# A change to a kernel

A Trainium2 kernel in Tile. Each change is traced through the code before it is run; then its result is given, and at the end why.

## The inputs

The reference program's inputs, by name, type and shape:

~~~text
L0_attn_x: float32 [2, 1024, 256]
L0_attn_Wq: float32 [256, 256]
L0_attn_Wk: float32 [256, 256]
L0_attn_Wv: float32 [256, 256]
L0_attn_Wo: float32 [256, 256]
L0_ffn_w_gate_up: float32 [2048, 256]
L0_ffn_w_down: float32 [256, 1024]
L1_attn_Wq: float32 [2048, 256]
L1_attn_Wk: float32 [512, 256]
L1_attn_Wv: float32 [512, 256]
L1_attn_Wo: float32 [256, 2048]
L1_attn_Wkc: float32 [32, 128]
L1_attn_Wgslc: float32 [16, 256]
L1_attn_Wgswa: float32 [16, 256]
L1_ffn_w_gate: float32 [1024, 256]
L1_ffn_w_up: float32 [1024, 256]
L1_ffn_w_down: float32 [256, 1024]
L2_attn_W_in: float32 [256, 4640]
L2_attn_b_in: float32 [4640]
L2_attn_conv_w: float32 [2560, 4]
L2_attn_conv_b: float32 [2560]
L2_attn_A_log: float32 [32]
L2_attn_D_param: float32 [32]
L2_attn_dt_bias: float32 [32]
L2_attn_norm_w: float32 [2048]
L2_attn_W_out: float32 [2048, 256]
L2_attn_b_out: float32 [256]
L2_attn_mup_vector: float32 [4640]
L2_ffn_w1: float32 [704, 256]
L2_ffn_w2: float32 [704, 256]
L2_ffn_w3: float32 [256, 704]
L3_attn_Ws: float32 [256, 32]
L3_attn_Wa: float32 [256, 32]
L3_attn_Wo: float32 [256, 256]
L3_attn_bo: float32 [256]
L3_ffn_router_w: float32 [256, 16]
L3_ffn_W1: float32 [16, 256, 512]
L3_ffn_W2: float32 [16, 512, 256]
~~~

## The kernel

This version passes the check below. Parts that the changes do not touch are left out, as marked.

~~~python
import math
from contextlib import ExitStack
import concourse.bass as bass
import concourse.tile as tile
from concourse import mybir
from concourse._compat import with_exitstack
F32, I32, U32 = mybir.dt.float32, mybir.dt.int32, mybir.dt.uint32
AF = mybir.ActivationFunctionType
ALU = mybir.AluOpType
AX = mybir.AxisListType
PSUM = bass.MemoryType.PSUM
P = 128
B, T, D = 2, 1024, 256
NT = B * T // P
NB = B * T // 512
TPB = 4
QT = T // P
NSLOT = 47
# ... lines 19 to 25 stand in the diff
    V, S, G, PE = nc.vector, nc.scalar, nc.gpsimd, nc.tensor
    keep = ctx.enter_context(tc.tile_pool(name="keep", bufs=1))
    ring = ctx.enter_context(tc.tile_pool(name="ring", bufs=7))
    dram = ctx.enter_context(tc.tile_pool(name="dram", bufs=1, space=bass.MemoryType.DRAM))
    def load(dst, src):
        nc.sync.dma_start(out=dst, in_=src)
    def slot(name):
        return ring.tile([P, 2048], F32, tag="w", name=name)
    def part(t, at, k, m):
        return t[:, at : at + k * m].rearrange("p (k m) -> p k m", k=k)
    def rows(src):
        return src.rearrange("(k p) m -> p k m", p=P)
    def kept(name, shape):
        return keep.tile(shape, F32, tag=name, name=name)
    cst = kept("cst", [P, C_COLS])
    load(cst, a["cst"])
    ident = cst[:, C_ID : C_ID + P]
    negmask = cst[:, C_NEG : C_NEG + P]
    gt = cst[:, C_GT : C_GT + P]
    le = cst[:, C_LE : C_LE + P]
    ones = cst[:, C_ONE : C_ONE + P]
    sel = cst[:, C_SEL : C_SEL + 135]
    xs = []
    xsrc = a["x"].rearrange("b (i p) d -> (b i) p d", p=P)
    for i in range(NT):
# ... lines 51 to 58 stand in the diff
        xns, xnT = [], []
        for blk in range(NB):
            mv = pool.tile([P, TPB, 2], F32, tag="mv", name=f"mv{layer}_{blk}", bufs=2)
            for t in range(TPB):
                st = pool.tile([P, 6], F32, tag="st", name=f"st{layer}_{blk}_{t}", bufs=2)
                V.bn_stats(st, xs[blk * TPB + t])
                V.bn_aggr(mv[:, t, :], st)
            sd = pool.tile([P, TPB], F32, tag="sd", name=f"sd{layer}_{blk}", bufs=2)
            S.activation(sd, mv[:, :, 1], AF.Sqrt, bias=eps_t)
            rs = pool.tile([P, TPB], F32, tag="rs", name=f"rs{layer}_{blk}", bufs=2)
            V.reciprocal(rs, sd)
            for t in range(TPB):
                i = blk * TPB + t
                xn = pool.tile([P, D], F32, tag="xn", name=f"xn{layer}_{i}", bufs=xn_bufs)
                V.tensor_scalar(
                    xn, xs[i], mv[:, t, 0:1], rs[:, t : t + 1], op0=ALU.subtract, op1=ALU.mult
                )
                xns.append(xn)
            xt = keep.tile([P, 2, 512], F32, tag=f"xnT{blk}", name=f"xnT{layer}_{blk}")
            for k in range(2):
                pt = psum.tile([P, TPB, P], F32, tag="A", name=f"ln_ps{layer}_{blk}_{k}")
                for t in range(TPB):
                    PE.transpose(pt[:, t, :], xns[blk * TPB + t][:, k * P : (k + 1) * P], ident)
                S.copy(xt[:, k, :], pt.rearrange("p t q -> p (t q)"))
            xnT.append(xt)
        return xns, xnT
    def tok(xnT, i, k):
        return xnT[i // TPB][:, k, (i % TPB) * P : (i % TPB + 1) * P]
    def mm(out_, lhsT, rhs, first, last):
        PE.matmul(out_, lhsT=lhsT, rhs=rhs, start=first, stop=last)
    def add_to_x(i, ps):
        V.tensor_tensor(xs[i], ps, xs[i], ALU.add)
    def psum_pool(name):
        return tc.tile_pool(name=name, bufs=2, space=PSUM, reuse_waits="tile")
    def work_pool(name):
        return tc.tile_pool(name=name, bufs=2, reuse_waits="tile")
    turn = [0]
    def evacuate(dst, src):
        turn[0] += 1
        if turn[0] % 2:
            S.copy(dst, src)
        else:
            V.tensor_copy(dst, src)
    def softmax(pool, sc, n, pr, total, name):
        V.tensor_tensor(sc[:, n - P : n], sc[:, n - P : n], negmask, ALU.add)
        nmax = pool.tile([P, 1], F32, tag="nmax", name=f"nmax{name}", bufs=4)
        V.tensor_reduce(nmax, sc[:, :n], axis=AX.X, op=ALU.max, negate=True)
        S.activation(pr, sc[:, :n], AF.Exp, bias=nmax, accum_out=total)
    def ffn(pool, psum, xnT, layer, nh, gate_w, up_w, down_w, func):
        for blk in range(NB):
            hs = []
            for h, n in enumerate(nh):
                gp = psum.tile([P, 512], F32, tag="A", name=f"g{layer}_{blk}_{h}")
                up = psum.tile([P, 512], F32, tag="S", name=f"u{layer}_{blk}_{h}")
# ... lines 113 to 121 left out
            for t in range(TPB):
                op = psum.tile([P, D], F32, tag="O", name=f"d{layer}_{blk}_{t}")
                for h, n in enumerate(nh):
                    mm(op, hs[h][:n, t * P : (t + 1) * P], down_w(h), h == 0, h == len(nh) - 1)
                add_to_x(blk * TPB + t, op)
    def load_swiglu(gu_src, down_src, layer):
        gu = [slot(f"gu{layer}_{k}") for k in range(2)]
        for k in range(2):
            load(gu[k], gu_src[k * P : (k + 1) * P, :])
        dn = part(slot(f"dn{layer}"), 0, 8, D)
        load(dn, rows(down_src))
        return gu, dn
    w0a, w0b = slot("w0a"), slot("w0b")
    wq0, wk0, wv0 = (part(w0a, 512 * n, 2, D) for n in range(3))
    wo0 = part(w0b, 0, 4, D)
    load(wq0, rows(a["L0_wq"]))
    load(wk0, rows(a["L0_wk"]))
# ... lines 139 to 148 left out
        _, xnT = norm(pool, psum, 0, 5)
    with work_pool("l0") as pool, tc.tile_pool(
        name="l0_ps", bufs=1, space=PSUM, reuse_waits="tile"
    ) as psum:
        tabs = pool.tile([P, 2, T], F32, tag="tabs", name="tabs0", bufs=1)
        load(tabs, a["L0_rope"])
        load(wv0, rows(a["L0_wv"]))
        gu0, dn0 = load_swiglu(a["L0_gu"], a["L0_dn"], 0)
        load(wo0, rows(a["L0_wo"]))
        dnf = dn0.rearrange("p h d -> p (h d)")
        S.activation(dnf, dnf, AF.Copy, scale=0.5)
        turned = [
            [dram.tile([2 * P, T], F32, tag=f"{what}{b}", name=f"{what}{b}") for what in ("qd", "kd")]
            for b in range(B)
        ]
        nms = [pool.tile([P, 4, 4, 32], F32, tag=f"nm{n}", name=f"nm0_{n}", bufs=1) for n in range(2)]
        for nm in nms:
            G.memset(nm, 0.0)
        acc = psum.tile([P, 2, 256], F32, tag="O", name="acc0")
        def banks(of, n_, name):
            return [of.tile([P, 512], F32, tag=f"{name}{n}", name=f"{name}{n}") for n in range(n_)]
# ... lines 170 to 175 left out
        def bank():
            free.append(free.pop(0))
            return free[-1]
        def rotary(b, w_, c):
# ... lines 180 to 188 left out
            V.tensor_tensor(rot, ps, tabs[:, 0, cols].unsqueeze(1).to_broadcast([P, 2, 256]), ALU.mult)
# ... lines 190 to 193 left out
            G.tensor_tensor(rot, rot, t2, ALU.add)
            load(turned[b][w_].rearrange("(n p) t -> p n t", n=2)[:, :, cols], rot)
        qk, os_, vs = {}, {}, {}
        def fetch(b, g):
            both = []
            for w_ in range(2):
                t_ = pool.tile([P, T], F32, tag="qk", name=f"qk{b}_{g}_{w_}", bufs=8)
                G.memset(t_, float(w_))
                for j in range(4):
                    load(t_[32 * j + 1 : 32 * j + 17, :], turned[b][w_].rearrange("(r h) t -> h r t", h=16)[4 * g + j])
                both.append(t_)
            qk[b, g] = both
        def values(b, j):
# ... lines 207 to 210 left out
            for t in range(2):
                v = pool.tile([P, 16 * 17 + 15], F32, tag="v", name=f"v0_{b}_{2 * j + t}", bufs=10)
                G.memset(v, 1.0)
# ... lines 214 to 218 left out
        def maxima(mx, b, g, qt, c, w):
# ... lines 220 to 224 left out
            if c + w == n:
                V.tensor_tensor(
                    mx[:, :, w - P : w], mx[:, :, w - P : w],
                    negmask.unsqueeze(1).to_broadcast([P, 4, P]), ALU.add,
                )
            dst = nms[g % 2][:, qt % 4, :, 0:1]
            if c == 0:
                V.tensor_reduce(dst, mx[:, :, :w], axis=AX.X, op=ALU.max, negate=True)
            else:
                m2 = pool.tile([P, 4, 1], F32, tag="m2", name=f"m2{b}{g}{qt}{c}", bufs=4)
                V.tensor_reduce(m2, mx[:, :, :w], axis=AX.X, op=ALU.max, negate=True)
                V.tensor_tensor(dst, dst, m2, ALU.min)
        def take_off(mx, b, g, h):
# ... lines 238 to 241 left out
            V.tensor_tensor(q[:, cols], mx[:, 0, :], q[:, cols], ALU.add)
        def scores(sc, b, pair, jp, qc, kb):
# ... lines 244 to 253 left out
            if kb >= 2 * qc:
                pm = pT.rearrange("p j g q -> p (j g) q")[:, :, :P]
                G.affine_select(
# ... lines 257 to 276 left out
        def divide(b, pair, jp, h):
# ... lines 278 to 285 left out
            G.tensor_copy(rx, rc.unsqueeze(2).to_broadcast([P, 16, 32]))
            def back():
# ... lines 288 to 292 left out
            return back
        def project(b, pair, qt):
            i = b * QT + qt
            yp = bank()[:, :D]
# ... lines 297 to 300 left out
        def hidden(blk, h):
# ... lines 302 to 309 left out
            V.scalar_tensor_tensor(th, th, 1.0, ps[:, 0], op0=ALU.add, op1=ALU.mult)
# ... lines 311 to 313 left out
        def down(blk, t):
            op = bank()[:, :D]
# ... lines 316 to 322 left out
        begun, soon, later = [], [], []
# ... lines 324 to 330 left out
        def fill(us):
            owed[0] += us
            while owed[0] > 0 and (begun or soon or later):
                cost, work = (begun or soon or later).pop(0)
# ... lines 335 to 350 left out
        pairs = [(b, pair) for b in range(B) for pair in range(2)]
# ... lines 352 to 365 left out
        def round_(n, mx, sc):
# ... lines 367 to 387 left out
            if waiting[0]:
                b, pair, jp, qc, kb, _ = waiting[0]
                keep_sums(b, pair, jp, qc, kb)
                if kb == 2 * qc + 1 and qc % 2:
                    def division(b=b, pair=pair, jp=jp, h=qc // 2):
                        back = divide(b, pair, jp, h)
                        soon.insert(0, (0.45, back))
                    soon.append((1.2, division))
                    if jp == 1:
                        for qt in range(4 * (qc // 2), 4 * (qc // 2) + 4):
                            soon.append((0.85, lambda b=b, pair=pair, qt=qt: project(b, pair, qt)))
                if (b, pair, jp, qc) == (0, 1, 1, 3) and kb % 2:
                    soon.insert(0, (1.7, lambda j=kb // 2: values(1, j)))
            waiting[0] = now
        def phase(name):
            return tc.tile_pool(name=name, bufs=1, space=PSUM, reuse_waits="tile")
        with phase("l0_open") as some:
            free[1:] = banks(some, 6, "open")
            opening()
            free[:] = [m0]
        with phase("l0_max") as xp:
            mx = xp.tile([P, 4, 512], F32, tag="X", name="mx0")
            with phase("l0_lead") as some:
                free[1:] = banks(some, 2, "lead")
                for n in range(LEAD):
                    round_(n, mx, None)
                while begun:
                    fill(1.7)
                free[:] = [m0]
            with phase("l0_sc") as yp:
                sc = yp.tile([P, 2, 2, 256], F32, tag="Y", name="sc0")
                for n in range(LEAD, len(second_pass) + LEAD + 1):
                    round_(n, mx, sc)
        while begun or soon or later:
            fill(10.0)
    tc.no_sync_barrier()
    w1q = [slot(f"w1q{k}") for k in range(2)]
    w1kv = slot("w1kv")
    w1o = [part(slot(f"w1o{k}"), 0, 8, D) for k in range(2)]
    for k in range(2):
        load(w1q[k], a["L1_wq"][k * P : (k + 1) * P, :])
    w1k, w1v = part(w1kv, 0, 2, 512), part(w1kv, 1024, 2, 512)
    load(w1k, rows(a["L1_wk"]))
    load(w1v, rows(a["L1_wv"]))
    for k in range(2):
        load(w1o[k], rows(a["L1_wo"][k * 1024 : (k + 1) * 1024, :]))
# ... lines 434 to 444 stand in the diff
    with work_pool("l1") as pool, tc.tile_pool(
        name="l1_ps", bufs=1, space=PSUM, reuse_waits="tile"
    ) as psum:
        tabs = pool.tile([P, 2, T], F32, tag="tabs", name="tabs1", bufs=1)
        load(tabs, a["L1_rope"])
        gu1, dn1 = load_swiglu(a["L1_gu"], a["L1_dn"], 1)
        def pe(out_, lhsT, rhs, first, last):
            tc.keep_in_program_order(PE.matmul(out_, lhsT=lhsT, rhs=rhs, start=first, stop=last))
        def pe_t(out_, in_):
            tc.keep_in_program_order(PE.transpose(out_, in_, ident))
        m1 = psum.tile([P, 512], F32, tag="M", name="m1")
        free = [m1]
        def bank():
            free.append(free.pop(0))
            return free[-1]
        gate = pool.tile([P, NT, 16], F32, tag="gate", name="gate1", bufs=1)
        def gates1():
            gp = bank().rearrange("p (i c) -> p i c", i=NT)
            for i in range(NT):
                for k in range(2):
                    pe(gp[:, i], tok(xnT, i, k), w1g[:, k, :], k == 0, k == 1)
            sg = pool.tile([P, NT, 32], F32, tag="t2", name="sg1")
            S.activation(sg, gp, AF.Sigmoid)
            V.tensor_tensor(gate, sg[:, :, :16], sg[:, :, 16:], ALU.add)
        def rope(dst, ps, cols, name):
            V.tensor_tensor(dst, ps, tabs[:, 0, cols], ALU.mult)
            t2 = pool.tile([P, 512], F32, tag="t2", name=f"t2{name}")
            V.tensor_tensor(t2[0:64], ps[64:128], tabs[64:128, 1, cols], ALU.mult)
            V.tensor_tensor(t2[64:128], ps[0:64], tabs[0:64, 1, cols], ALU.mult)
            G.tensor_tensor(dst, dst, t2, ALU.add)
        groups = [(b, g) for b in range(B) for g in range(4)]
        kTs, qTs, vgs = {}, {}, {}
        def key(b, g, h):
            if (b, g) not in kTs:
                kTs[b, g] = pool.tile([P, T], F32, tag="k1", name=f"kT1_{b}_{g}")
            cols = slice(h * 512, (h + 1) * 512)
            kp = bank()
            for k in range(2):
                pe(kp, w1k[:, k, g * P : (g + 1) * P], xnT[2 * b + h][:, k, :], k == 0, k == 1)
            rope(kTs[b, g][:, cols], kp, cols, f"k{b}_{g}_{h}")
        def query(b, g, j, h):
# ... lines 486 to 507 left out
        def phase(name):
            return tc.tile_pool(name=name, bufs=1, space=PSUM, reuse_waits="tile")
# ... lines 510 to 515 left out
        with phase("l1_main") as main:
            def scores(b, g, qt, j):
# ... lines 518 to 520 left out
                sc = main.tile([P, T], F32, tag="S", name=f"sc{nm}", bufs=2)
# ... lines 522 to 530 left out
                G.tensor_scalar(
# ... lines 532 to 535 left out
            def outputs(b, g, qt, prs):
# ... lines 537 to 539 left out
                    tp = main.tile([P, 4, P], F32, tag="T", name=f"tp{nm}_{kb}", bufs=2)
# ... lines 541 to 558 left out
                def project(oT):
                    yp = bank()[:, :D]
# ... lines 561 to 572 left out
            def unit(make):
                nonlocal owed, since
                for _, work in early.pop(u, []):
# ... lines 576 to 582 left out
                if fills and owed > 0 and since > 2.2:
                    cost, work = fills.pop(0)
# ... lines 585 to 587 left out
                for _, work in late.pop(u, []):
                    work()
                return pr
            for n, (b, g) in enumerate(groups):
# ... lines 592 to 610 left out
                while due and due[-1] in fills:
                    fills.pop(0)[1]()
# ... lines 613 to 620 left out
    w2o = [part(slot(f"w2o{k}"), 0, 8, D) for k in range(2)]
    for k in range(2):
        load(w2x[k], a["L2_win"][k * P : (k + 1) * P, 2048:4096])
    load(w2r, rows(a["L2_win"][:, 4096:4640]))
    for k in range(2):
        load(w2z[k], a["L2_win"][k * P : (k + 1) * P, 0:2048])
    for k in range(2):
        load(w2o[k], rows(a["L2_wout"][k * 1024 : (k + 1) * 1024, :]))
    pf = rest2[:, 0 : 172]
    load(pf, a["L2_pf"])
# ... lines 631 to 633 left out
    load(pd, a["L2_ph"].partition_broadcast(P))
    bo2 = rest2[:, 172 : 428]
    load(bo2, a["L2_bout"].partition_broadcast(P))
    nwD = rest2[:, 428 : 460]
    load(nwD, a["L2_nwD"])
# ... lines 639 to 642 left out
        _, xnT = norm(pool, psum, 2, 5)
    with work_pool("l2") as pool, tc.tile_pool(
        name="l2_ps", bufs=2, space=PSUM, reuse_waits="tile"
    ) as psum:
# ... lines 647 to 652 left out
        V.tensor_tensor(tap3[:, 1], tap3[:, 1], cb, ALU.add)
# ... lines 654 to 656 left out
        for i in range(NT):
            G.tensor_tensor(xs[i], xs[i], bo2, ALU.add)
# ... lines 659 to 675 left out
        def tokens(blk):
# ... lines 677 to 680 left out
        def steps2(blk):
            xb, cols = tokens(blk)
# ... lines 683 to 687 left out
            def heads(row):
                return pd[:, row, :].unsqueeze(1).to_broadcast([P, 2, 32])
            u = small("u", blk)
            with tc.high_priority():
                V.tensor_tensor(u, dp, heads(0), ALU.add)
            V.tensor_tensor(u, u, heads(1), ALU.mult)
            V.tensor_tensor(u, u, heads(2), ALU.add)
# ... lines 695 to 705 left out
            for c in (15, 13, 11, 9, 7, 5, 3):
                V.scalar_tensor_tensor(s, s, 1.0 / c, w, op0=ALU.add, op1=ALU.mult)
            V.scalar_tensor_tensor(s, s, 1.0, z, op0=ALU.add, op1=ALU.mult)
            V.tensor_scalar_mul(s, s, 2.0)
            dt = small("dt", blk, bufs=2)
            V.scalar_tensor_tensor(
                dt.rearrange("p t h -> p (t h)"), uf, 0.0, s, op0=ALU.max, op1=ALU.add
            )
            dA = small("dA", blk, bufs=2)
            V.tensor_tensor(dA, dt, negA.unsqueeze(1).to_broadcast([P, 2, 32]), ALU.mult)
            V.tensor_scalar_max(dA, dA, NEG)
            dts[blk] = dt, dA
        def project(blk, f):
            xb, cols = tokens(blk)
# ... lines 720 to 735 left out
            if blk % PB == 0:
                G.memset(xp[:, :, 0:3], 0.0)
            else:
                G.tensor_copy(xp[:, :, 0:3], hist[:, f : f + 2, :])
# ... lines 740 to 749 left out
            G.tensor_copy(hist[:, f : f + 2, :], xp[:, :, 256:259])
            for n in range(2):
                for k in range(3):
                    c = 4 * (f + n) + k
                    V.scalar_tensor_tensor(
                        dst[:, n] if k == 2 else pp[:, n], xp[:, n, k : k + 256], cw[:, c : c + 1],
                        pp[:, n], op0=ALU.mult, op1=ALU.add,
# ... lines 757 to 761 left out
        def prepare(blk, t, hs, fill, now):
# ... lines 763 to 769 left out
            def decay(q, a):
                g = q + 4 * a
                dm = pool.tile([P, 4, P], F32, tag="dm", name=f"dm{nm}_{g}")
                G.tensor_tensor(
                    dm, le.unsqueeze(1).to_broadcast([P, 4, P]),
                    dAc[:, 4 * g : 4 * g + 4].unsqueeze(2).to_broadcast([P, 4, P]), ALU.mult,
# ... lines 776 to 781 left out
            def times_dt(q):
# ... lines 783 to 786 left out
                with tc.high_priority():
                    V.tensor_tensor(
                        xd.rearrange("p (a j) c -> p a j c", a=2),
                        tp.rearrange("p (a f) (h c) -> p a (f h) c", a=2, h=2),
                        by_quad(dt[:, t, :], q).unsqueeze(3).to_broadcast([P, 2, 4, 64]), ALU.mult,
                    )
                c["xd"][q] = xd
            def from_start(a):
                dAx = pool.tile([P, 4, 4, 32], F32, tag="dAx", name=f"dAx{nm}_{a}")
                src = dAc[:, 16 * a : 16 * a + 16].rearrange("p (g j) -> p j g", g=4)
                G.tensor_copy(dAx, src.unsqueeze(3).to_broadcast([P, 4, 4, 32]))
# ... lines 798 to 807 left out
                G.tensor_tensor(cd, cd, cT.unsqueeze(1).to_broadcast([P, 4, P]), ALU.mult)
# ... lines 809 to 821 left out
            def masked(q):
# ... lines 823 to 826 left out
                with tc.high_priority():
                    V.tensor_tensor(cp, cp, le.unsqueeze(1).to_broadcast([P, 2, P]), ALU.mult)
                    for a in range(2):
                        ml = c["ml"][q, a]
                        V.tensor_tensor(
                            ml, ml, cp[:, a, :].unsqueeze(1).to_broadcast([P, 4, P]), ALU.mult
# ... lines 833 to 852 left out
        def scan(blk, t, hs):
# ... lines 854 to 859 left out
            if not last:
                for q in qs:
                    xe = pool.tile([P, 8, 64], F32, tag="xe", name=f"xe{nm}_{q}")
                    G.tensor_tensor(
                        xe.rearrange("p (a j) c -> p a j c", a=2),
                        c["xd"][q].rearrange("p (a j) c -> p a j c", a=2),
                        by_quad(c["de"], q).unsqueeze(3).to_broadcast([P, 2, 4, 64]), ALU.mult,
# ... lines 867 to 871 left out
            for n, q in enumerate(qs):
# ... lines 873 to 878 left out
            if not first:
                for a in range(2):
                    for j in range(0, 4, 2):
                        for jj in (j, j + 1):
                            for n, q in enumerate(qs):
# ... lines 884 to 888 left out
            for n, q in enumerate(qs):
                for a in range(2):
                    for f in range(2):
                        y, g = quads[blk, q][:, 2 * a + f, ct], 2 * q + 8 * a + f
                        with tc.high_priority():
                            V.scalar_tensor_tensor(
                                y, y, Dp[:, g : g + 1], yps[n][:, a, f], op0=ALU.mult, op1=ALU.add
                            )
            if not last:
# ... lines 898 to 907 left out
                V.tensor_tensor(
                    sf, sf,
                    c["carry"][r].rearrange("p a j -> p (a j)").unsqueeze(2).to_broadcast([64, 8, 64]), ALU.mult,
                )
                with tc.high_priority():
                    V.tensor_tensor(sf, sp[r].rearrange("p a (h c) -> p (a h) c", h=4), sf, ALU.add)
        def gate(blk, f):
            xb, cols = tokens(blk)
# ... lines 916 to 925 left out
            G.tensor_tensor(y, y, zs, ALU.mult)
# ... lines 927 to 946 left out
        def output(blk, t, gs):
            op = bank("A", [P, 2, D], f"op2_{blk}_{t}_{gs[0]}")
            ct = slice(t * P, (t + 1) * P)
            for n, g in enumerate(gs):
# ... lines 951 to 955 left out
            for n, g in enumerate(gs):
                x = xs[2 * blk + t]
                with tc.high_priority():
                    V.scalar_tensor_tensor(
                        x, op[:, n], gates[blk][:, t, g : g + 1], x, op0=ALU.mult, op1=ALU.add
# ... lines 961 to 972 left out
        shapes = {"w1": (2, 704), "w2": (2, 704), "w3": (6, D)}
        ab, th = rest2[:, 696:699], rest2[:, 700:706].rearrange("p (w n) -> p w n", w=2)
        def fetch_ternary(*names):
            for name in names:
                k, m = shapes[name]
                wt = part(slot(f"q{name}"), 0, k, m)
                if name == "w3":
                    G.memset(wt[64:P, 5, :], 0.0)
                    load(wt[:, 0:5, :], rows(a["L2_w3"][0:640, :]))
                    load(wt[0:64, 5, :], a["L2_w3"][640:704, :])
                else:
                    load(wt, rows(a[f"L2_{name}"]))
                tern[name] = wt
        def sizes(n):
            V.tensor_reduce(
                ab[:, n : n + 1], tern[f"w{n + 1}"], axis=AX.XY, op=ALU.add, apply_absolute_value=True
            )
        def thresholds(ns, tp):
            pe(tp, ones, ab[:, ns], True, True)
            V.tensor_scalar(th[:, 0, ns], tp, 1.0 / (704 * 256), 1e-8, op0=ALU.mult, op1=ALU.add)
            V.tensor_scalar_mul(th[:, 1, ns], th[:, 0, ns], -0.5)
            V.tensor_scalar_mul(th[:, 0, ns], th[:, 0, ns], 0.5)
        def ternary(pool, n):
# ... lines 996 to 998 left out
            V.scalar_tensor_tensor(wf, wf, th[:, 0, n : n + 1], low, op0=ALU.is_gt, op1=ALU.subtract)
        for blk in range(N2 + 1):
            for i in range(4):
# ... lines 1002 to 1044 left out
                while new or other:
                    if new:
                        work.append(new.pop(0))
                    for _ in range(-(-len(other) // (len(new) + 1))):
                        work.append(other.pop(0))
# ... lines 1050 to 1052 left out
                    if i == 2:
                        work.append(lambda: silu(quads[nxt, 0]))
                    if i == 3:
                        work.insert(1, lambda: silu(quads[nxt, 1]))
                if blk < N2:
                    if i < 3:
                        after = (blk, (i + 1) // 2, (i + 1) % 2)
                    else:
                        after = (nxt, 0, 0) if nxt < N2 else None
                    share = len(work) // 5 or 1
                    def fill():
                        for _ in range(share):
                            if work:
                                work.pop(0)()
                    def now():
                        if blk % PB == 0 and i == 0 and blk:
                            V.memset(state, 0.0)
                        scan(blk, t, hs)
                    if after:
                        prepare(*after, fill, now)
                    else:
                        fill()
                        now()
                for w in work:
                    w()
    tc.no_sync_barrier()
    def pe(out_, lhsT, rhs, first, last):
        tc.keep_in_program_order(PE.matmul(out_, lhsT=lhsT, rhs=rhs, start=first, stop=last))
    def pe_t(out_, in_):
        tc.keep_in_program_order(PE.transpose(out_, in_, ident))
    osrc = out.rearrange("b (i p) d -> (b i) p d", p=P)
    with work_pool("l3") as pool, tc.tile_pool(
        name="l3_ps", bufs=2, space=PSUM, reuse_waits="tile"
    ) as shared:
        def bank(name):
            return shared.tile([P, 512], F32, tag="M", name=name)
        def one(tag, shape, dt=F32):
            return pool.tile(shape, dt, tag=tag, name=tag, bufs=1)
        w3sa = one("w3sa", [P, 2, 64])
        w3o = one("w3o", [P, 2, D])
        bo3 = one("bo3", [P, D])
# ... lines 1094 to 1100 stand in the diff
            G.memset(t_, 0.0)
        hot = one("hot", [P, 32, 16])
        tops = one("tops", [P, 2, NT])
        acc = one("acc", [P, 33, 16])
        V.memset(acc[:, 0, :], 0.0)
        posl = one("posl", [P, 32])
        def column(r, i):
            return i // TPB * 8 + r * TPB + i % TPB
        def normalise(blk):
            mv = pool.tile([P, TPB, 2], F32, tag="mv", name=f"mv3_{blk}")
            for t in range(TPB):
                st = pool.tile([P, 6], F32, tag="st", name=f"st3_{blk}_{t}")
                V.bn_stats(st, xs[blk * TPB + t])
                V.bn_aggr(mv[:, t, :], st)
            sd = pool.tile([P, TPB], F32, tag="sd", name=f"sd3_{blk}")
            S.activation(sd, mv[:, :, 1], AF.Sqrt, bias=eps_t)
            rs = pool.tile([P, TPB], F32, tag="rs", name=f"rs3_{blk}")
# ... lines 1118 to 1124 stand in the diff
            for t in range(TPB):
                i = blk * TPB + t
                G.tensor_tensor(xs[i], xs[i], bo3, ALU.add)
        def turned(blk, k):
            if k == 0:
                xnT3[blk] = keep.tile([P, 2, 512], F32, tag=f"xnT{blk}", name=f"xnT3_{blk}")
            pt = bank(f"ln3_{blk}_{k}")
            for t in range(TPB):
                pe_t(pt[:, t * P : (t + 1) * P], xns[blk * TPB + t][:, k * P : (k + 1) * P])
            S.copy(xnT3[blk][:, k, :], pt)
        idx = eidx.unsqueeze(1).to_broadcast([P, TPB, 16])
        def route(blk):
            rp = bank(f"rt{blk}")[:, : TPB * 16].rearrange("p (t e) -> p t e", t=TPB)
            for t in range(TPB):
                for k in range(2):
                    pe(rp[:, t], xnT3[blk][:, k, t * P : (t + 1) * P], wr[:, k, :], k == 0, k == 1)
            lg = pool.tile([P, TPB, 16], F32, tag="lg", name=f"lg{blk}")
            V.tensor_copy(lg, rp)
            for r in range(2):
                mx = tops[:, r, blk * TPB : (blk + 1) * TPB]
                wide = mx.unsqueeze(2).to_broadcast([P, TPB, 16])
                V.tensor_reduce(mx, lg, axis=AX.X, op=ALU.max)
                at = pool.tile([P, TPB, 16], F32, tag="at", name=f"at{blk}_{r}")
                V.tensor_tensor(at, lg, wide, ALU.is_equal)
                V.tensor_tensor(at, at, idx, ALU.mult)
                fi = pool.tile([P, TPB], F32, tag="fi", name=f"fi{blk}_{r}")
                V.tensor_reduce(fi, at, axis=AX.X, op=ALU.min)
                hm = hot[:, column(r, blk * TPB) : column(r, blk * TPB) + TPB, :]
                V.tensor_tensor(
                    hm, idx, fi.unsqueeze(2).to_broadcast([P, TPB, 16]), ALU.is_equal
                )
                if r == 0:
                    V.scalar_tensor_tensor(lg, hm, -3e38, lg, op0=ALU.mult, op1=ALU.add)
        def count(blk):
            cols = slice(blk * 8, blk * 8 + 8)
            hm = hot[:, cols, :]
            cp = bank(f"cnt{blk}")[:, :256].rearrange("p (w j e) -> p w j e", w=2, j=8)
            for w_, by in enumerate((ones, le)):
                pe(cp[:, w_].rearrange("p j e -> p (j e)"), by, hm.rearrange("p j e -> p (j e)"), True, True)
            for j in range(8):
                at = blk * 8 + j
                V.tensor_tensor(acc[:, at + 1, :], cp[:, 0, j], acc[:, at, :], ALU.add)
            place = pool.tile([P, 8, 16], F32, tag="place", name=f"place{blk}")
            V.tensor_tensor(place, cp[:, 1], acc[:, cols, :], ALU.add)
            V.tensor_tensor(place, place, hm, ALU.mult)
            V.tensor_reduce(posl[:, cols], place, axis=AX.X, op=ALU.add)
        posi = one("posi", [P, 32], U32)
        whoi = one("whoi", [P, NSLOT], I32)
        def places():
            ends = [one(f"ends{n}", [P, 8 + 16]) for n in range(2)]
            for n in range(2):
                V.memset(ends[n], 0.0)
            more = one("more", [P, 16, 16])
            V.tensor_tensor(
                more, acc[:, 32, :].unsqueeze(2).to_broadcast([P, 16, 16]),
                steps[:, 0:16].unsqueeze(1).to_broadcast([P, 16, 16]), ALU.is_gt,
            )
            nsl = one("nsl", [P, 16])
            V.tensor_reduce(nsl, more, axis=AX.X, op=ALU.add)
            V.tensor_copy(ends[0][:, 8:24], nsl)
            for n, by in enumerate((1, 2, 4, 8)):
                V.tensor_tensor(
                    ends[(n + 1) % 2][:, 8:24], ends[n % 2][:, 8:24], ends[n % 2][:, 8 - by : 24 - by],
                    ALU.add,
                )
            end = ends[0][:, 8:24]
            base = one("base", [P, 16])
            V.tensor_tensor(base, end, nsl, ALU.subtract)
            V.tensor_scalar(base, base, 128.0, -1.0, op0=ALU.mult, op1=ALU.add)
            first = one("first", [P, 32, 16])
            V.tensor_tensor(first, hot, base.unsqueeze(1).to_broadcast([P, 32, 16]), ALU.mult)
            pos = one("pos", [P, 32])
# ... lines 1197 to 1202 stand in the diff
                    past, steps[:, 16:].unsqueeze(2).to_broadcast([P, NSLOT, 16]),
                    end.unsqueeze(1).to_broadcast([P, NSLOT, 16]), ALU.is_ge,
                )
            )
            who = one("who", [P, NSLOT])
            V.tensor_reduce(who, past, axis=AX.X, op=ALU.add)
            V.tensor_scalar_min(who, who, 15.0)
            V.tensor_copy(whoi, who)
        def send():
            for i in range(NT):
                for r in range(2):
# ... lines 1214 to 1220 stand in the diff
        def shares():
            p2 = one("p2", [P, NT])
            V.tensor_tensor(p2, tops[:, 1], tops[:, 0], ALU.subtract)
            S.activation(p2, p2, AF.Exp)
            p1 = one("p1", [P, NT])
            V.tensor_scalar_add(p1, p2, 1.0)
            V.reciprocal(p1, p1)
            V.tensor_tensor(p2, p2, p1, ALU.mult)
            return p1, p2
        def state_action(b, h):
            cols = slice(h * 512, (h + 1) * 512)
            pp = bank(f"sa{b}_{h}")
            for k in range(2):
                pe(pp[:64], w3sa[:, k, :], xnT3[2 * b + h][:, k, :], k == 0, k == 1)
            S.activation(sTs[b][0:32, cols], pp[0:32], AF.Copy, scale=1.0 / math.sqrt(32.0))
            S.copy(aTs[b][0:32, cols], pp[32:64])
        xws = {}
        def values(i):
            vp = bank(f"xw{i}")[:, :D]
            for k in range(2):
                pe(vp, tok(xnT3, i, k), w3o[:, k, :], k == 0, k == 1)
            xws[i] = one(f"xw{i}", [P, D])
            S.copy(xws[i], vp)
        def attend(b, ps, wp, qts):
            prs, ahead = {}, list(qts)
            def scores():
                qt = ahead.pop(0)
                n, i = (qt + 1) * P, b * QT + qt
                sc = ps.tile([P, T], F32, tag="S", name=f"sc3_{i}")
                for c in range(0, n, 512):
                    cols = slice(c, min(c + 512, n))
                    pe(sc[:, cols], sTs[b][:, qt * P : n], aTs[b][:, cols], True, True)
                pr = wp.tile([P, T], F32, tag="pr3", name=f"pr3_{i}", bufs=3)
                total = wp.tile([P, 1], F32, tag="total3", name=f"total3_{i}", bufs=4)
                softmax(wp, sc, n, pr[:, :n], total, f"3_{i}")
                r = wp.tile([P, 1], F32, tag="r3", name=f"r3_{i}", bufs=4)
                V.reciprocal(r, total)
                prs[qt] = pr, r
            scores()
            yield
            scores()
            yield
            for qt in qts:
                i = b * QT + qt
                pr, r = prs.pop(qt)
                made = {}
                def turn(c):
                    m = min(4, qt + 1 - c)
                    tp = ps.tile([P, 4, P], F32, tag="T", name=f"tp3_{i}_{c}")
                    for kb in range(m):
                        pe_t(tp[:, kb, :], pr[:, (c + kb) * P : (c + kb + 1) * P])
                    made[c] = wp.tile([P, 4, P], F32, tag="pT3", name=f"pT3_{i}_{c}", bufs=3)
# ... lines 1273 to 1279 left out
                op = bank(f"op3_{i}")[:, :D]
# ... lines 1281 to 1287 left out
                V.scalar_tensor_tensor(xs[i], op, r, xs[i], op0=ALU.mult, op1=ALU.add)
# ... lines 1289 to 1291 left out
        ) as psum:
            load(w3sa, rows(a["L3_wsa"]))
            load(w3o, rows(a["L3_wo"]))
            load(wr, rows(a["L3_router"]))
            load(bo3, a["L3_bo"].partition_broadcast(P))
            load(eidx, a["eidx"].partition_broadcast(P))
            load(steps, a["steps"].partition_broadcast(P))
            nh = [P] * 5 + [64]
            hs = {}
            def gated(blk, h):
                n, hc = nh[h], slice(h * P, h * P + nh[h])
                gp = psum.tile([P, 512], F32, tag="G", name=f"g2_{blk}_{h}")
# ... lines 1304 to 1311 left out
            def down(blk, t):
                op = psum.tile([P, D], F32, tag="O", name=f"d2_{blk}_{t}")
                for h, n in enumerate(nh):
# ... lines 1315 to 1321 left out
            for blk in range(NB):
                for h in range(6):
# ... lines 1324 to 1326 left out
                            down(blk - 1, t)
                        normalise(blk - 1)
                        beside = [
                            lambda k=k, blk=blk: turned(blk - 1, k) for k in range(2)
                        ] + [lambda blk=blk: route(blk - 1), lambda blk=blk: count(blk - 1)]
                    elif h > 1 and beside:
                        beside.pop(0)()
            last = NB - 1
            for h in range(2):
                state_action(0, h)
            for t in range(TPB):
                down(last, t)
            normalise(last)
            for i in range(4):
                values(i)
            for k in range(2):
                turned(last, k)
            for i in range(4, 6):
                values(i)
            route(last)
            state_action(1, 0)
            for i in range(6, 10):
                values(i)
            count(last)
            places()
            send()
            state_action(1, 1)
            for i in range(10, NT):
                values(i)
        with work_pool("l3w") as wp:
            with tc.tile_pool(name="at0_ps", bufs=2, space=PSUM, reuse_waits="tile") as psum:
                for _ in attend(0, psum, wp, range(QT)):
                    pass
                p1, p2 = shares()
                for _ in attend(1, psum, wp, range(4)):
                    pass
            with tc.tile_pool(name="moe_ps", bufs=2, space=PSUM, reuse_waits="tile") as psum:
                w1s, w2s, xgTs, ehs = {}, {}, {}, {}
                def fetch(s):
                    ex = nc.sync.value_load(whoi[0:1, s : s + 1], min_val=0, max_val=15)
                    we = slot(f"we{s}")
# ... lines 1368 to 1376 stand in the diff
                    tp = psum.tile([P, 2, P], F32, tag="X", name=f"xgp{s}")
                    for k in range(2):
# ... lines 1379 to 1384 stand in the diff
                        for k in range(2):
                            pe(hp[:, h, :], w1s[s][:, k, h * P : (h + 1) * P], xgTs[s][:, k, :], k == 0, k == 1)
                    ehs[s] = wp.tile([P, 4, P], F32, tag="eh", name=f"eh{s}", bufs=3)
                    S.activation(ehs[s], hp, AF.Silu)
                def back(s):
                    op = psum.tile([P, D], F32, tag="E", name=f"eo{s}")
                    for h in range(4):
# ... lines 1392 to 1398 stand in the diff
                    rows_of(s)
                for s in range(NSLOT + 2):
                    if s + 3 < NSLOT:
                        rows_of(s + 3)
                    if s + 6 < NSLOT:
                        fetch(s + 6)
                    if s < NSLOT:
                        tokens(s)
                    if 0 <= s - 1 < NSLOT:
                        up(s - 1)
# ... lines 1409 to 1427 stand in the diff
                    collect(i)
def _constants():
    import numpy as np
    f = np.float32
    r = np.arange(P)
    cst = np.zeros((P, C_COLS), f)
    cst[:, C_ID : C_ID + P] = np.eye(P)
    cst[:, C_NEG : C_NEG + P] = np.where(r[None, :] > r[:, None], NEG, 0.0)
    cst[:, C_GT : C_GT + P] = r[:, None] > r[None, :]
# ... lines 1437 to 1442 stand in the diff
    rope0 = np.stack([np.repeat(np.cos(ang), 16, 0), np.repeat(np.sin(ang), 16, 0)], 1).astype(f)
    inv = (f(1.0) / np.power(f(10000.0), np.arange(0, P, 2, dtype=f) / f(P))).astype(f)
    ang = (pos[:, None] * inv[None, :]).astype(f).astype(np.float64).T
    rope1 = np.stack(
        [
            np.concatenate([np.cos(ang), np.cos(ang)], 0),
            np.concatenate([np.sin(ang), -np.sin(ang)], 0),
        ],
        1,
    ).astype(f)
    eidx = (np.arange(16, dtype=f) - 16.0).astype(f)
    steps = np.concatenate([np.arange(16) * 128, np.arange(NSLOT)]).astype(f)
    return {"cst": cst, "L0_rope": rope0, "L1_rope": rope1, "eidx": eidx, "steps": steps}
def _laid_out(i):
    import numpy as np
    i = {k: np.asarray(v) for k, v in i.items()}
    c = np.ascontiguousarray
    def halves(w):
        return w.reshape(16, 2, 8, D).transpose(1, 2, 0, 3).reshape(256, D).T
    wo = np.zeros((16, 32, D), np.float32)
    wo[:, 1:17] = i["L0_attn_Wo"].T.reshape(2, 2, 2, 2, 16, D).transpose(0, 2, 3, 1, 4, 5).reshape(16, 16, D)
    win, b_in, mup = i["L2_attn_W_in"], i["L2_attn_b_in"], i["L2_attn_mup_vector"]
    by_tile = lambda v: v.reshape(-1, P).T
    taps = i["L2_attn_conv_w"].reshape(20, P, 4).transpose(1, 0, 2).reshape(P, 80)
    a = {
        "x": i["L0_attn_x"],
        "L0_wq": halves(i["L0_attn_Wq"]),
        "L0_wk": halves(i["L0_attn_Wk"]),
        "L0_wv": i["L0_attn_Wv"].T,
        "L0_wo": wo.reshape(512, D),
        "L0_gu": i["L0_ffn_w_gate_up"].T,
        "L0_dn": i["L0_ffn_w_down"].T,
        "L1_wq": i["L1_attn_Wq"].T,
        "L1_wk": i["L1_attn_Wk"].T,
        "L1_wv": i["L1_attn_Wv"].T,
        "L1_wo": i["L1_attn_Wo"].T,
        "L1_wg": np.concatenate([i["L1_attn_Wgslc"], i["L1_attn_Wgswa"]], 0).T,
        "L1_gu": np.concatenate([i["L1_ffn_w_gate"], i["L1_ffn_w_up"]], 0).T,
        "L1_dn": i["L1_ffn_w_down"].T,
        "L2_win": win,
        "L2_wout": i["L2_attn_W_out"],
        "L2_pf": np.concatenate(
# ... lines 1485 to 1492 left out
        "L2_ph": np.stack([b_in[4608:], mup[4608:], i["L2_attn_dt_bias"], i["L2_attn_A_log"]]),
        "L2_nwD": np.concatenate(
            [by_tile(i["L2_attn_norm_w"]), by_tile(np.repeat(i["L2_attn_D_param"], 64))], 1
# ... lines 1496 to 1500 left out
        "L3_wsa": np.concatenate([i["L3_attn_Ws"], i["L3_attn_Wa"]], 1),
# ... lines 1502 to 1508 left out
def kernel(**inputs):
# ... lines 1510 to 1518 left out
    out = nc.dram_tensor("out_0", (B, T, D), F32, kind="ExternalOutput").ap()
    with tile.TileContext(nc) as tc:
        kernel_body(tc, args, out)
    return _run(nc, [arrays], core_ids=[0]).results[0]["out_0"]
~~~

## The check

Each version is built for the chip and then run in the instruction-level simulator with its race detector on. The run must end, and the outputs must be finite and agree with the reference within bounds. A version can fail by a data race, a semaphore race, a deadlock, NaN or inf, wrong values, a read of memory that it has not written, or a refusal by the build. The simulator fills memory that was never written with NaN and refuses most reads of bytes that still belong to an earlier tile. Tile gives a tile its slot at its first write; tiles of one tag take their slots in the order in which the code first writes them, while other ready work may be reordered; a deadlock over slots is found when the kernel is built.

## Change 1, to the kernel above

~~~diff
--- before.py
+++ after.py
@@ -19,7 +19,9 @@
 EPS = 1e-5
 NEG = -1e30
 C_ID, C_NEG, C_GT, C_LE, C_ONE, C_SEL = 0, 128, 256, 384, 512, 640
-C_COLS = 776
+C_ROW = 776
+C_COLS = 778
+ROW = D + 2
 @with_exitstack
 def kernel_body(ctx: ExitStack, tc: tile.TileContext, a: dict, out: bass.AP):
     nc = tc.nc
@@ -51,8 +53,8 @@
         xt = kept(f"x{i}", [P, D])
         nc.scalar.dma_start(out=xt, in_=xsrc[i])
         xs.append(xt)
-    sent = dram.tile([NSLOT * P, D], F32, tag="sent", name="sent")
-    done = dram.tile([NSLOT * P, D], F32, tag="done", name="done")
+    sent = dram.tile([NSLOT * P, ROW], F32, tag="sent", name="sent")
+    done = dram.tile([3 * B * T + P, D], F32, tag="done", name="done")
     eps_t = kept("eps", [P, 1])
     V.memset(eps_t, EPS)
     def norm(pool, psum, layer, xn_bufs):
@@ -434,11 +436,12 @@
     w1g = kept("w1g", [P, 2, 32])
     load(w1g, rows(a["L1_wg"]))
     with work_pool("l1n") as pool, psum_pool("l1n_ps") as psum:
-        none = pool.tile([P, D], F32, tag="none", name="none", bufs=1)
+        none = pool.tile([P, ROW], F32, tag="none", name="none", bufs=1)
         G.memset(none, 0.0)
+        G.tensor_scalar_add(none[:, D : D + 1], cst[:, C_ROW : C_ROW + 1], 2.0 * B * T)
         nc.scalar.dma_start(
             out=sent.rearrange("(s p) d -> p s d", p=P),
-            in_=none.unsqueeze(1).to_broadcast([P, NSLOT, D]),
+            in_=none.unsqueeze(1).to_broadcast([P, NSLOT, ROW]),
         )
         V.tensor_scalar_mul(w1k, w1k, 1.0 / math.sqrt(128.0))
         _, xnT = norm(pool, psum, 1, 5)
@@ -1094,7 +1097,10 @@
         wr = one("wr", [P, 2, 16])
         eidx = one("eidx", [P, 16])
         steps = one("steps", [P, 16 + NSLOT])
-        xns, xnT3 = {}, {}
+        xna = one("xna", [P, NT, ROW])
+        xns, xnT3 = {i: xna[:, i, :D] for i in range(NT)}, {}
+        for i in range(NT):
+            G.tensor_scalar_add(xna[:, i, D : D + 1], cst[:, C_ROW : C_ROW + 1], float(i * P))
         sTs = [one(f"sT{b}", [P, T]) for b in range(B)]
         aTs = [one(f"aT{b}", [P, T]) for b in range(B)]
         for t_ in sTs + aTs:
@@ -1118,7 +1124,6 @@
             V.reciprocal(rs, sd)
             for t in range(TPB):
                 i = blk * TPB + t
-                xns[i] = one(f"xn{i}", [P, D])
                 (G if t % 2 and blk < NB - 1 else V).tensor_scalar(
                     xns[i], xs[i], mv[:, t, 0:1], rs[:, t : t + 1], op0=ALU.subtract, op1=ALU.mult
                 )
@@ -1197,6 +1202,10 @@
             V.tensor_reduce(pos, first, axis=AX.X, op=ALU.add)
             V.tensor_tensor(pos, pos, posl, ALU.add)
             V.tensor_copy(posi, pos)
+            V.tensor_copy(
+                xna[:, :, D + 1].rearrange("p (b t) -> p b t", b=NB),
+                pos.rearrange("p (b r t) -> p b r t", b=NB, r=2)[:, :, 0, :],
+            )
             past = one("past", [P, NSLOT, 16])
             tc.keep_in_program_order(
                 V.tensor_tensor(
@@ -1214,7 +1223,7 @@
                     j = column(r, i)
                     it = G.indirect_dma_start(
                         out=sent, out_offset=bass.IndirectOffsetOnAxis(ap=posi[:, j : j + 1], axis=0),
-                        in_=xns[i], in_offset=None, bounds_check=NSLOT * P - 1, oob_is_err=False,
+                        in_=xna[:, i, :], in_offset=None, bounds_check=NSLOT * P - 1, oob_is_err=False,
                     )
                     tc.declare_no_dep(it.ins, group="sends", reason="rows of different places")
                     tc.add_to_no_dep_group("sends", it.ins)
@@ -1368,9 +1377,9 @@
                     w1s[s], w2s[s] = part(we, 0, 2, 512), part(we, 1024, 4, D)
                     load(w1s[s], a["L3_W1"][bass.ds(ex, 1)].rearrange("e (k p) m -> p (e k) m", p=P))
                     load(w2s[s], a["L3_W2"][bass.ds(ex, 1)].rearrange("e (k p) m -> p (e k) m", p=P))
-                xgs = {}
+                xgs, rows3 = {}, {}
                 def rows_of(s):
-                    xgs[s] = wp.tile([P, D], F32, tag="xg", name=f"xg{s}", bufs=5)
+                    xgs[s] = wp.tile([P, ROW], F32, tag="xg", name=f"xg{s}", bufs=6)
                     load(xgs[s], sent[s * P : (s + 1) * P, :])
                 def tokens(s):
                     xg = xgs.pop(s)
@@ -1379,6 +1388,16 @@
                         pe_t(tp[:, k, :], xg[:, k * P : (k + 1) * P])
                     xgTs[s] = wp.tile([P, 2, P], F32, tag="xgT", name=f"xgT{s}", bufs=3)
                     V.tensor_copy(xgTs[s], tp)
+                    row = wp.tile([P, 1], F32, tag="row", name=f"row{s}", bufs=4)
+                    G.tensor_scalar(
+                        row, xg[:, D + 1 : D + 2], cst[:, C_ROW : C_ROW + 1], float(s * P),
+                        op0=ALU.subtract, op1=ALU.is_equal,
+                    )
+                    G.tensor_scalar(
+                        row, row, float(B * T), xg[:, D : D + 1], op0=ALU.mult, op1=ALU.add
+                    )
+                    rows3[s] = wp.tile([P, 1], U32, tag="rowi", name=f"rowi{s}", bufs=4)
+                    G.tensor_copy(rows3[s], row)
                 def up(s):
                     hp = psum.tile([P, 4, P], F32, tag="H", name=f"hp{s}")
                     for h in range(4):
@@ -1392,7 +1411,12 @@
                         pe(op, ehs[s][:, h, :], w2s[s][:, h, :], h == 0, h == 3)
                     y = wp.tile([P, D], F32, tag="ey", name=f"ey{s}", bufs=4)
                     V.tensor_copy(y, op)
-                    G.dma_start(out=done[s * P : (s + 1) * P, :], in_=y)
+                    it = G.indirect_dma_start(
+                        out=done, out_offset=bass.IndirectOffsetOnAxis(ap=rows3.pop(s)[:, 0:1], axis=0),
+                        in_=y, in_offset=None, bounds_check=3 * B * T + P - 1, oob_is_err=False,
+                    )
+                    tc.declare_no_dep(it.ins, group="results", reason="rows of different tokens and choices")
+                    tc.add_to_no_dep_group("results", it.ins)
                 for s in range(6):
                     fetch(s)
                 for s in range(3):
@@ -1409,19 +1433,15 @@
                     if s - 2 >= 0:
                         back(s - 2)
             with tc.tile_pool(name="at1_ps", bufs=2, space=PSUM, reuse_waits="tile") as psum:
+                ways = done[: 2 * B * T, :].rearrange("(r i p) d -> p i r d", r=2, p=P)
                 def collect(i):
-                    for r, pr_ in enumerate((p1, p2)):
-                        y = wp.tile([P, D], F32, tag="back", name=f"back{i}_{r}", bufs=8)
-                        j = column(r, i)
-                        G.indirect_dma_start(
-                            out=y, out_offset=None, in_=done,
-                            in_offset=bass.IndirectOffsetOnAxis(ap=posi[:, j : j + 1], axis=0),
-                            bounds_check=NSLOT * P - 1, oob_is_err=False,
+                    y = wp.tile([P, 2, D], F32, tag="back", name=f"back{i}", bufs=6)
+                    load(y, ways[:, i])
+                    for r, pr_ in enumerate((p2, p1)):
+                        V.scalar_tensor_tensor(
+                            xs[i], y[:, r], pr_[:, i : i + 1], xs[i], op0=ALU.mult, op1=ALU.add
                         )
-                        V.scalar_tensor_tensor(
-                            xs[i], y, pr_[:, i : i + 1], xs[i], op0=ALU.mult, op1=ALU.add
-                        )
-                    load(osrc[i], xs[i])
+                    nc.scalar.dma_start(out=osrc[i], in_=xs[i])
                 for _ in attend(1, psum, wp, range(4, QT)):
                     pass
                 for i in range(NT):
@@ -1437,6 +1457,7 @@
     cst[:, C_LE : C_LE + P] = r[:, None] <= r[None, :]
     cst[:, C_ONE : C_ONE + P] = 1.0
     cst[:, C_SEL + 7] = 1.0
+    cst[:, C_ROW] = r
     pos = np.arange(T, dtype=f)
     inv = (f(1.0) / np.power(f(10000.0), np.arange(8, dtype=f) / f(8))).astype(f)
     ang = (pos[:, None] * inv[None, :]).astype(f).astype(np.float64).T
~~~

### Trace

1. The diff, hunk by hunk.
- Constants: `C_ROW = 776`, `C_COLS` 776→778, `ROW = 258`; `cst` grows by two columns.
- DRAM: `sent` becomes [6016, 258]; `done` becomes [3·2048+128 = 6272, 256].
- `l1n`: `none` becomes [P, 258]; GpSimd writes column 256; the broadcast DMA fills `sent` 258 wide.
- `l3`: new tile `xna` [P, 16, 258]; `xns[i]` are views of it; GpSimd writes column 256 per tile.
- `normalise`: tiles `xn{i}` removed.
- `places`: new Vector copy of `pos` into `xna[:, :, 257]`.
- `send`: the scatter source becomes `xna[:, i, :]`.
- `rows_of`: `xg` 258 wide, bufs 5→6.
- `tokens`: new tags `row` (F32) and `rowi` (U32), bufs 4, three GpSimd instructions.
- `back`: the store into `done` becomes an indirect scatter in the no-dep group "results".
- `collect`: one plain load of [P, 2, D], order `(p2, p1)`, output store on the Scalar queue.
- `_constants`: `cst[:, C_ROW] = r`.

2. Constant. Column 776 holds the partition number. `sel` spans 640:775, so it does not overlap. Column 777 is zero from `np.zeros` and is loaded with the rest. The lines 1510 to 1518 that declare the inputs are left out.

3. Padding rows of `sent`. `G.memset(none, 0.0)` covers all 258 columns; then column 256 becomes p + 4096. Both GpSimd instructions write column 256 of `none` on the same partitions, and the DMA reads it, so Tile orders them and the DMA after both. Each padding row holds tag p + 4096 and column 257 = 0. The DMA writes 128·47 runs of 1032 bytes, 376 per engine, far below 65,535.

4. Is every byte of `xna[:, i, :]` written before `send`? Columns 0:256 come from `normalise(blk)` for blk 0..2 inside the loop and `normalise(last)` after it. Column 256 comes from the loop at allocation: i·128 + p, the token number 0..2047. Column 257 comes from `places()`, which the code calls directly before `send()`. The transposes in `turned` read only `[:, k*P:(k+1)*P]` of the view. All 258 columns have a writer before the scatter reads them.

5. Indexing of the copy. `column(r, i) = i//4·8 + r·4 + i%4`, so `pos` is laid out (b r t) with b=4, r=2, t=4. The slice `[:, :, 0, :]` is `column(0, 4b+t)`. The destination `xna[:, :, 257]` rearranged (b t) is tile i = 4b+t. For i=0: column 0; i=6: column 10 = 1·8+0+2; i=15: column 27 = 3·8+3. These match. The destination steps 258 elements inside a row of 4128, so no later dim leaves the partition. Column 257 holds the place of the first choice (r=0, the largest logit).

6. Row computation in `tokens(s)`. First: `(xg[:,257] − p) == s·128`, 1 when the row s·128+p of `sent` is the token's first-choice place. Second: `row·2048 + xg[:,256]`. The scalars mix one [P,1] F32 pointer and one immediate each; all operands are SBUF, legal for GpSimd. All values are below 2^24 and exact in fp32.
- First choice of token n: row n + 2048.
- Second choice: its place differs from the first (another expert, since `lg` is lowered by 3e38 at the first), flag 0, row n.
- Padding: column 257 = 0, flag 1 only if p + s·128 = 0. Otherwise row p + 4096. At s=0, p=0 padding would give 6144, inside `bounds_check` 6271. With a non-empty first expert that place holds a real token: `base` = −1, `posl` = 1, `pos` = 0.

7. Does `collect` pair weights with the right half? `ways` splits rows 0..4095 as (r i p): r=0 is rows 0..2047, the second choice, paired with `p2`; r=1 is the first choice, paired with `p1`. `shares` gives `p2 = exp(top1−top0)·p1`, the weight of the second. The swap `(p2, p1)` matches step 6.

8. Are rows 0..4095 of `done` all written? Each token is sent twice. The slots needed are Σ ceil(count/128) over 16 experts with total 4096, at most 32 + 15 = 47 = `NSLOT`. So each place lies under 6016, each is processed by some s in 0..46, and each of the 4096 rows gets one write. Rows from 4096 up are never read. The loads in `collect` are outside the no-dep group and keep their dependence on the writes to `done`.

9. Uniqueness inside one scatter. The Trainium skill, "DMA: Bandwidth & Descriptors", requires destination indices to be unique within one indirect DMA. Real rows are distinct, and padding rows p + 4096 differ by partition. This holds.

10. Uniqueness across scatters. `tc.declare_no_dep(it.ins, group="results", ...)` removes the write-after-write edges among the 47 scatters, on the claim "rows of different tokens and choices". Does padding respect it? The padding row is p + 4096 with no term in s. The number of padding rows is 6016 − 4096 = 1920 over 128 partitions, 15 per partition on average, so rows 4096..4223 of `done` are each written by many scatters, whatever the routing. Slots past the last used one are wholly padding: with about 40 used, s = 40..46 each write all of rows 4096..4223. If all 47 are used, partly filled slots share high partitions instead.

11. Does anything else order two such scatters? `y` has tag `ey`, bufs 4: the copy into `ey{s}` waits for scatter s−4 to release its slot, so scatter s follows the completion of s−4. `rowi` has bufs 4: `rowi{s}` is written in trip s and read by `back(s)` in trip s+2, and its write waits for scatter s−4 as well. Scatter s−1 has no such chain in code order, and at the last slot s−2 and s−3 have none either. For s=46, scatters 43, 44, 45 may be in flight. The same page states that DMAs through one queue or engine are not ordered in their writes; only the completion semaphore orders them. The old store wrote `done[s*P:(s+1)*P]`, disjoint per s; group "sends" writes distinct places. Here adjacent padded slots write the same DRAM bytes with no order. The padding results are zero and unread, but the accesses are still unordered writes.

12. Slots and space. `xg`: trip s writes `xg{s+3}` and reads `xg{s}`, 4 live of 6. `row` is consumed at once; `rowi` has 3 live of 4. No slot cycle arises. Growth per partition: `xna` 16512 against 16384 bytes, `xg` 6·1032 against 5·1024, `back` 12288 against 8192, about 5.3 KiB; the total cannot be formed from the printed lines.

13. Weighing. Values, coverage and indices close in steps 4 to 8, and no operand is illegal by the printed lines. The one fault found is the overlap on `done` rows 4096..4223 between neighbouring scatters, with the ordering removed by the declaration. The overlap is certain when two adjacent slots pad the same partition, as trailing empty slots do. The forecast is a data race on DRAM in the expert loop; the outputs would otherwise be right.

Verdict before the run: it fails with a data race (chance of passing: 36 in 100).

### Result

The version failed with a data race.

~~~text
RaceCondition: Single-core race (core 0)
WRITE(done_98) without proper synchronization with prior op WRITE(done_98) that updates DMASW3_49 to 160, but this WRITE only waited on DMASW3_49 >= 144. Both are SDMA packets (numbered per (queue, engine) ring, over the whole run, in the order their producers registered them): prior is packet #75 on SWDGE queue 0 (qPoolDynamic) engine 0; current is packet #76 on SWDGE queue 0 (qPoolDynamic) engine 0: same ring (engine 0), but no packet from #75 up to (not including) #76 carries DMB or WB, and a bit on the later packet itself orders nothing before it. Remedy: DMB or WB on the earlier packet (o [cut]
Prior Instruction I-22330 :  PL DMACopy wait:S[Pool_49]>=1137 out=[dt.float32@done_98_set:[[256, 6272], [1, 256]]] in=[dt.float32@ey43_22326_set:[[256, 128], [1, 256]], dt.uint32@rowi43_22246_set:[[1, 128], [1, 1]], R[Pool_val_6271_22328]] queue=qPoolDynamic mode=Copy oob_is_err=False cce_op=AluOpType.bypass single_packet=False ant_dge_precooked=False  update:S[DMASW3_49]+=16
Current Instruction I-22361 :  PL DMACopy wait:S[Pool_49]>=1138 out=[dt.float32@done_98_set:[[256, 6272], [1, 256]]] in=[dt.float32@ey44_22357_set:[[256, 128], [1, 256]], dt.uint32@rowi44_22277_set:[[1, 128], [1, 1]], R[Pool_val_6271_22359]] queue=qPoolDynamic mode=Copy oob_is_err=False cce_op=AluOpType.bypass single_packet=False ant_dge_precooked=False  update:S[DMASW4_49]+=16
~~~

## Trying a fix

Steps 10 and 11 found it: the results scatters of s=43 (I-22330, ey43, packet #75) and s=44 (I-22361, ey44, packet #76) both write padding rows of done_98; the later waited for DMASW3_49 >= 144, not 160. The remedy text is cut. Padding needs rows distinct per slot.

~~~diff
--- before.py
+++ after.py
@@ -55,5 +55,5 @@
         xs.append(xt)
     sent = dram.tile([NSLOT * P, ROW], F32, tag="sent", name="sent")
-    done = dram.tile([3 * B * T + P, D], F32, tag="done", name="done")
+    done = dram.tile([2 * B * T + NSLOT * P, D], F32, tag="done", name="done")
     eps_t = kept("eps", [P, 1])
     V.memset(eps_t, EPS)
@@ -1389,5 +1389,10 @@
                     xgTs[s] = wp.tile([P, 2, P], F32, tag="xgT", name=f"xgT{s}", bufs=3)
                     V.tensor_copy(xgTs[s], tp)
-                    row = wp.tile([P, 1], F32, tag="row", name=f"row{s}", bufs=4)
+                    both = wp.tile([P, 2], F32, tag="row", name=f"row{s}", bufs=4)
+                    row, pad = both[:, 0:1], both[:, 1:2]
+                    G.tensor_scalar(
+                        pad, xg[:, D : D + 1], cst[:, C_ROW : C_ROW + 1], 2.0 * B * T,
+                        op0=ALU.subtract, op1=ALU.is_equal,
+                    )
                     G.tensor_scalar(
                         row, xg[:, D + 1 : D + 2], cst[:, C_ROW : C_ROW + 1], float(s * P),
@@ -1398,5 +1403,8 @@
                     )
                     rows3[s] = wp.tile([P, 1], U32, tag="rowi", name=f"rowi{s}", bufs=4)
-                    G.tensor_copy(rows3[s], row)
+                    G.tensor_scalar(
+                        pad, pad, float(s * P), row, op0=ALU.mult, op1=ALU.add
+                    )
+                    G.tensor_copy(rows3[s], pad)
                 def up(s):
                     hp = psum.tile([P, 4, P], F32, tag="H", name=f"hp{s}")
@@ -1414,5 +1422,5 @@
                     it = G.indirect_dma_start(
                         out=done, out_offset=bass.IndirectOffsetOnAxis(ap=rows3.pop(s)[:, 0:1], axis=0),
-                        in_=y, in_offset=None, bounds_check=3 * B * T + P - 1, oob_is_err=False,
+                        in_=y, in_offset=None, bounds_check=2 * B * T + NSLOT * P - 1, oob_is_err=False,
                     )
                     tc.declare_no_dep(it.ins, group="results", reason="rows of different tokens and choices")
~~~

Padding now goes to 4096 + 128s + p, distinct for every slot and partition, at most 10111, the new bound. A real tag minus p is at most 2047, so real rows keep their index. Place 0 always holds a real token, which keeps 6144 free of a false flag. The `row` tile grows by four bytes, `done` by 3840 DRAM rows. A second fault in the collecting loads or the enlarged tiles may still show, but passing is likely. Chance of passing: 83 in 100.

The patched version passed the check.

The pass bears out the cause: with padding rows distinct per slot, the scatters in "results" no longer overlap, and outputs agreed with the reference; the patched version was not run on a chip. The patch cures the fault by addresses and adds no wait between scatters. It gives up no part of the change, at the price of two more GpSimd instructions per slot and 3840 more rows of `done`. The printed code shows no further place to mend.

## Why change 1 failed

The Trainium skill, "DMA: Bandwidth & Descriptors", gives the deciding rule: one queue does not order two DMAs' writes; the ordering that a kernel author has is a wait on the completion semaphore. A no-dependency group is therefore sound only where its writes are disjoint or something else orders them. Before the change each store had its own 128 rows of `done`.

By the code, `ways` covers only `done[: 2 * B * T, :]`, so the racing rows are never read and outputs on a chip would likely stay right (not run).

The trace in hindsight. Step 10 decided it: the padding row has "no term in s" while "results" removes the write edges. Step 11 looked for a chain between neighbouring scatters, and the message shows that 44 is not ordered after 43. At least two statements need correcting. Step 10 overstates with "each written by many scatters, whatever the routing": with all 47 slots used, partition 0 is never padding and row 4096 gets no write, although other rows still overlap. In step 12 the three listed growths sum to 128 + 1072 + 4096 = 5296 bytes, about 5.2 KiB, not 5.3 KiB. Neither changes the forecast.

Step 10's "about 40 used" was a guess at the routing; the message shows only that 43 and 44 overlap. Step 2 rested on left-out input declarations and step 12 left the space total open; the build succeeded, which settles both. The first run ended at the race and did not test the values of steps 4 to 8; the patched version keeps that indexing for real tokens and agreed with the reference.

To carry over. When indirect scatters are placed in a no-dependency group, compute the destination index of padding rows as well as real rows, and check that it differs across all DMAs of the group that nothing else orders, not only inside one. A shared dump row that is never read is still written without order.
